# A change to a kernel

A Trainium2 kernel in raw Bass. Each change is traced through the code before it is run; then its result is given, and at the end why.

## The inputs

From the reference program:

~~~python
kernel_name = 'mk_gps_d4_gnn_r32_4ba3d9'
~~~

The reference program's inputs, by name, type and shape:

~~~text
x: float32 [3125, 256]
src: int32 [50000]
dst: int32 [50000]
edge_attr_128: float32 [50000, 128]
edge_type_2: int32 [50000]
L0_gnn_W1: float32 [256, 256]
L0_gnn_att_src1: float32 [4, 64]
L0_gnn_att_dst1: float32 [4, 64]
L0_gnn_b1: float32 [256]
L0_gnn_W2: float32 [256, 256]
L0_gnn_att_src2: float32 [4, 64]
L0_gnn_att_dst2: float32 [4, 64]
L0_gnn_b2: float32 [256]
L0_mix_Wq: float32 [256, 256]
L0_mix_bq: float32 [256]
L0_mix_Wk: float32 [256, 256]
L0_mix_bk: float32 [256]
L0_mix_Wv: float32 [256, 256]
L0_mix_bv: float32 [256]
L0_mix_Wfc: float32 [256, 256]
L0_mix_bfc: float32 [256]
L0_ffn_gate_w: float32 [256, 8]
L0_ffn_gate_b: float32 [8]
L0_ffn_W1: float32 [8, 256, 512]
L0_ffn_b1: float32 [8, 512]
L0_ffn_W2: float32 [8, 512, 256]
L0_ffn_b2: float32 [8, 256]
L1_gnn_W1: float32 [256, 256]
L1_gnn_W2: float32 [256, 256]
L1_mix_w_qkv: float32 [256, 768]
L1_mix_b_qkv: float32 [768]
L1_mix_kln_g: float32 [32]
L1_mix_kln_b: float32 [32]
L1_mix_vln_g: float32 [32]
L1_mix_vln_b: float32 [32]
L1_mix_w1: float32 [256, 256]
L1_mix_b1: float32 [256]
L1_mix_w2: float32 [256, 256]
L1_mix_b2: float32 [256]
L1_ffn_gate_w: float32 [256, 8]
L1_ffn_gate_b: float32 [8]
L1_ffn_w1: float32 [8, 256, 1024]
L1_ffn_b1: float32 [8, 1024]
L1_ffn_w2: float32 [8, 1024, 256]
L1_ffn_b2: float32 [8, 256]
L2_gnn_Wn: float32 [256, 256]
L2_gnn_bn: float32 [256]
L2_gnn_We: float32 [256, 128]
L2_gnn_be: float32 [256]
L2_gnn_attn: float32 [1, 1, 256]
L2_mix_W_qkv: float32 [256, 384]
L2_mix_W_out: float32 [128, 256]
L2_mix_b_out: float32 [256]
L2_ffn_gate_w: float32 [256, 16]
L2_ffn_gate_b: float32 [16]
L2_ffn_w1: float32 [16, 256, 512]
L2_ffn_b1: float32 [16, 512]
L2_ffn_w2: float32 [16, 512, 256]
L2_ffn_b2: float32 [16, 256]
L2_ffn_gamma: float32 [256]
L2_ffn_beta: float32 [256]
L3_gnn_Wk: float32 [2, 256, 256]
L3_gnn_Wq: float32 [2, 256, 256]
L3_gnn_Wv: float32 [2, 256, 256]
L3_gnn_Wa: float32 [2, 256, 256]
L3_gnn_Watt: float32 [2, 32, 2, 8, 8]
L3_gnn_Wmsg: float32 [2, 32, 2, 8, 8]
L3_gnn_pri: float32 [2, 32, 2]
L3_gnn_skip: float32 [2]
L3_mix_w_qkv: float32 [1536, 256]
L3_mix_w_out: float32 [256, 512]
L3_mix_b_out: float32 [256]
L3_ffn_router_w: float32 [8, 256]
L3_ffn_w1: float32 [8, 256, 256]
L3_ffn_b1: float32 [8, 256]
L3_ffn_w2: float32 [8, 256, 256]
L3_ffn_b2: float32 [8, 256]
~~~

## The kernel

This version passes the check below. Parts that the changes do not touch are left out, as marked.

~~~python
from contextlib import ExitStack
import concourse.bass as bass
from concourse import mybir
F32 = mybir.dt.float32
BF16 = mybir.dt.bfloat16
I32 = mybir.dt.int32
U32 = mybir.dt.uint32
ALU = mybir.AluOpType
ACT = mybir.ActivationFunctionType
AX = mybir.AxisListType
N, D, E = 3125, 256, 50000
P = 125
NT = N // P
ER = E // P
EG = 4
TE = 416
# ... lines 17 to 29 left out
def later(i, n=2):
    return not isinstance(i, int) or i >= n
def piped(eng, count, stages, unroll=4):
    first = -(-(max(lag for lag, _ in stages) + unroll) // unroll) * unroll
    def step(i, u):
        for lag, body in stages:
            if not isinstance(i, int) or 0 <= i - lag < count:
                body(i - lag, (u - lag) % unroll)
    for i in range(first):
        step(i, i % unroll)
    last = count // unroll * unroll
    with eng.Fori(first // unroll, last // unroll) as k:
        for u in range(unroll):
            step(unroll * k + u, u)
    for i in range(last, count + max(lag for lag, _ in stages)):
        step(i, i % unroll)
class Core:
# ... lines 47 to 49 left out
    def dram(self, name, shape, dt=F32):
        return self.nc.dram_tensor(name, shape, dt, kind="Internal").ap()
# ... lines 52 to 66 left out
    def sb(self, name, shape, dt=F32):
        return self.ctx.enter_context(self.nc.sbuf_tensor(f"{self.name}_{name}", shape, dt))
    def psum(self, name, shape, dt=F32):
        return self.ctx.enter_context(self.nc.psum_tensor(f"{self.name}_{name}", shape, dt))
    def sem(self, name):
        self.sems.append(self.nc.alloc_semaphore(f"{self.name}_{name}"))
        return self.sems[-1]
# ... lines 74 to 99 left out
def sort_edges(core, keep):
# ... lines 101 to 121 left out
    with Phase(core, "prep") as keep2:
# ... lines 123 to 127 left out
        with Phase(core, "digits") as ph:
# ... lines 129 to 189 left out
            def _(act):
                for i in range(2):
                    act.wait_ge(turned, i + 1)
                    act.copy(rowsb[:, i, :, :], pt[:, :, :]).then_inc(rows_out, 1)
            @block.vector
            def _(v):
# ... lines 196 to 216 left out
                def score(g, b):
                    v.wait_ge(attr_in[b], 16 * (g // 2 + 1) if isinstance(g, int) else 8 * (g - b) + 16)
# ... lines 219 to 221 left out
                    v.tensor_reduce(ee[:, bass.ds(g * G, G)], prod[:, :, :], AX.X, ALU.add)
# ... lines 223 to 225 left out
        with Phase(core, "count") as ph:
# ... lines 227 to 261 left out
            def _(v):
# ... lines 263 to 289 left out
                v.tensor_reduce(bf[:, :], ct[:, :, :], AX.X, ALU.add)
                v.drain()
                v.tensor_scalar(core.e_blk[:, :], bf[:, :], -1.0, None, ALU.add)
        with Phase(core, "place") as ph:
# ... lines 294 to 302 left out
            stage = ph.sb("stage", [P, 4, G, 4], I32)
# ... lines 304 to 321 left out
            def _(pe):
# ... lines 323 to 333 left out
                piped(pe, NGU, [(0, count), (1, look)])
            @block.vector
            def _(v):
# ... lines 337 to 339 left out
                def hots(g, b):
                    v.wait_ge(rows_in[b % 2], 32 * (g // 2 + 1) if isinstance(g, int) else 16 * (g - b % 2 + 2))
                    if later(g, 4):
# ... lines 343 to 357 left out
                def run_on(j):
                    def body(g, b):
                        c = b % 2
                        last = run[:, c, j, :] if j else run[:, 1 - c, G, :]
                        if j == 0:
                            v.wait_ge(delta, g + 1)
                        if j or later(g, 1):
                            v.wait_ge(runs, g * G + j)
                        if j == 0:
                            v.tensor_copy(run[:, c, 0, :], last)
                        v.tensor_tensor(run[:, c, j + 1, :], last, p_delta[:, c, j * NT:(j + 1) * NT], ALU.add).then_inc(runs, 1)
                    return 1, body
                def ranks(g, b):
                    v.drain()
                    v.tensor_reduce(rank[:, b, :], eq[:, b % 2, :, :], AX.X, ALU.add)
                def place(g, b):
# ... lines 374 to 376 left out
                    v.tensor_reduce(posf[:, :], lk[:, :, :], AX.X, ALU.add)
# ... lines 378 to 380 left out
                    if later(g, 4):
                        v.wait_ge(scat[b], G * 16 * (g // 4) if isinstance(g, int) else G * 4 * (g - b))
                    v.tensor_copy(pos[:, b, :], posf2[:, :])
                    v.tensor_copy(stage[:, b, :, :], rec[:, bass.ds(g * G, G), :])
                    v.drain()
                    v.sem_inc(placed, 1)
                piped(v, NGU, [(0, hots)] + [s for j in range(G) for s in (same(j), run_on(j))] + [(0, ranks), (2, place)])
            @block.gpsimd
            def _(gp):
                def scatter(g, b):
                    gp.wait_ge(placed, g + 1)
                    gp.nop(nofuse=True)
                    for j in range(G):
                        gp.indirect_dma_start(recs, bass.IndirectOffsetOnAxis(ap=pos[:, b, j:j + 1].bitcast(U32), axis=0),
                                              stage[:, b, j, :], None).then_inc(scat[b], 16)
# ... lines 396 to 398 left out
    with Phase(core, "cols") as ph:
        R, J = 104, 4
# ... lines 401 to 458 left out
            for i, m in enumerate((row, first, loc)):
                for j in range(J):
                    mm = pe.transpose(pc[:, i, R * j:R * j + R], m[:, j, :], core.ident[0:R, 0:R])
            mm.then_inc(back, 1)
        @block.vector
        def _(v):
            v.memset(ends[:, :], -2.0)
            v.memset(fl[:, :, :], 0.0)
            v.wait_ge(loaded, 16)
            v.tensor_copy(dcol[:, :], rc[:, :, 1]).then_inc(cols, 1)
            v.tensor_copy(core.e_src[:, :], rc[:, :, 0])
            v.tensor_copy(core.e_srct[:, :], rc[:, :, 2])
            v.tensor_copy(core.e_ee[:, :], rc[:, :, 3].bitcast(F32))
            v.wait_ge(turned, 1)
            v.tensor_copy(drow[:, :, :], pt[:, :, :])
            v.drain()
            v.sem_inc(rows, 1)
            v.wait_ge(windows, 48)
            here, before, after = (win[:, i, :, :] for i in range(3))
            v.tensor_tensor(tl[:, 0, :], here[:, :, 0], before[:, :, 0], ALU.is_equal)
            v.tensor_scalar(tl[:, 2, :], here[:, :, 0], 0.0, None, ALU.is_ge)
            v.tensor_tensor(tl[:, 1, :], here[:, :, 127], before[:, :, 0], ALU.not_equal)
            v.tensor_scalar(loc[:, :, :], here, -62.0, 1.0 / P, ALU.add, ALU.mult)
            v.tensor_scalar(real[:, :, :], here, 0.0, None, ALU.is_ge)
            v.tensor_tensor(back_on[:, :, :], here, before[:, :, 0:1].to_broadcast([R, J, 128]), ALU.is_equal)
            v.tensor_tensor(first[:, :, :], here, before, ALU.not_equal)
            v.tensor_tensor(rst[:, 1, :, :], here, after, ALU.not_equal)
            v.drain()
            v.tensor_tensor(tl[:, 0, :], tl[:, 0, :], tl[:, 2, :], ALU.mult)
            v.tensor_scalar(row[:, :, :], loc[:, :, :], ROUND, -ROUND, ALU.add, ALU.add)
            v.tensor_scalar(rst[:, 0, :, :], first[:, :, :], -BIG, None, ALU.mult)
            v.tensor_scalar(rst[:, 1, :, :], rst[:, 1, :, :], -BIG, None, ALU.mult)
            v.drain()
            v.sem_inc(flagged, 1)
            v.tensor_tensor(first[:, :, :], first[:, :, :], real[:, :, :], ALU.mult)
            v.tensor_tensor(back_on[:, :, :], back_on[:, :, :], real[:, :, :], ALU.mult)
            v.scalar_tensor_tensor(out=loc[:, :, :], in0=row[:, :, :], scalar=-float(P), in1=here, op0=ALU.mult, op1=ALU.add)
            v.scalar_tensor_tensor(out=core.t_dst[:, :], in0=here[:, :, 0], scalar=1.0, in1=tl[:, 0, :], op0=ALU.add, op1=ALU.mult)
            v.drain()
            v.scalar_tensor_tensor(out=row[:, :, :], in0=loc[:, :, :], scalar=1.0, in1=real[:, :, :], op0=ALU.add, op1=ALU.mult)
            v.tensor_scalar(core.t_dst[:, :], core.t_dst[:, :], -1.0, None, ALU.add)
            v.drain()
            v.tensor_scalar(loc[:, :, :], row[:, :, :], -1.0, None, ALU.add)
            v.tensor_scalar(real[:, :, :], row[:, :, :], -1.0, float(P) + 1.0, ALU.mult, ALU.add)
            v.drain()
            v.tensor_tensor(real[:, :, :], real[:, :, :], back_on[:, :, :], ALU.mult)
            v.drain()
            v.tensor_tensor(row[:, :, :], loc[:, :, :], real[:, :, :], ALU.add)
            v.tensor_copy(loc16[:, :, :], loc[:, :, :])
            v.drain()
            v.sem_inc(made, 1)
            v.wait_ge(flags_in, 64)
            v.tensor_tensor(core.t_open[:, :], core.t_open[:, :], tl[:, 0, :], ALU.mult)
            for i in range(2):
                v.tensor_scalar(chain_r[:, 2, :, i], fl[:, i, :], -1.0, BIG, ALU.add, ALU.mult)
            v.memset(chain_r[:, 0, :, 0], 0.0)
            v.tensor_scalar(chain_r[:, 0, :, 1], fl[:, 1, :], -BIG, None, ALU.mult)
            v.tensor_scalar(chain_r[:, 1, :, 0], fl[:, 1, :], -BIG, None, ALU.mult)
            v.tensor_scalar(chain_r[:, 1, :, 1], nxt[:, :], -1.0, BIG, ALU.add, ALU.mult)
            v.drain()
            v.sem_inc(chained, 1)
            v.wait_ge(back, 1)
            v.tensor_copy(core.e_row[:, :], pc[:, 0, 0:TE])
            v.tensor_copy(core.e_first[:, :], pc[:, 1, 0:TE])
            v.tensor_copy(core.e_loc[:, :], pc[:, 2, 0:TE])
def blocks_of(core, engine, first, n):
    _, blks = core.nc.values_load_multi_w_load_instructions(
        core.e_blk[0:1, bass.ds(first, n)], engines=[engine], min_val=0, max_val=NT - 1,
        skip_runtime_bounds_check_because="sort_edges counts the blocks up, from 0 to at most NT - 1")
    return blks
def edge_pass(core, name, kind, H, CT, acc, refs, crow, table, idx, look=None):
    nc = core.nc
    NCH, R, HT = TE // CT, CT * H, CT // 2
    W = table.shape[1]
    F = D if kind == "hgt" else 0
    X = F + D
    WO = D + H + (H if kind == "gat" else 0)
    QT = 1 if kind == "ee" else CT // 4
    LT = BF16 if kind == "gat" else F32
    with Phase(core, name) as ph:
# ... lines 539 to 545 stand in the diff
        raw = ph.sb("raw", [128, 2, CT, H])
        x = ph.sb("x", [128, 2, CT, H])
        out = ph.psum("out", [P + 1, 4, 512])
        rows = ph.psum("rows", [R, 512])
        back = ph.psum("back", [128, 512])
        backv = back[:, 0:R].rearrange("p (t h) -> p t h", h=H)
        if kind != "ee":
            hot = ph.sb("hot", [128, 2, CT * 128], LT)
            found = ph.psum("found", [128, 2, 512])
        if kind == "gat":
            sums = ph.sb("sums", [128, CT, H])
            parts = ph.sb("parts", [P, NT, H, 3], BF16)
# ... lines 558 to 568 stand in the diff
        def every(k, b, n, per):
            return per * (k // n + 1) if isinstance(k, int) else per // n * (k - b % n + n)
        @block.gpsimd
        def _(gp):
            def indices(k, b):
                gp.tensor_copy(ix[:, b, :], idx[:, bass.ds(k * CT, CT)]).then_inc(s_ix, 1)
            def gather(k, b):
                if later(k, 4):
                    gp.wait_ge(s_out, CT * (k - 3))
                gp.wait_ge(s_ix, k + 1)
                gp.nop(nofuse=True)
# ... lines 580 to 586 stand in the diff
                if later(k):
                    sp.wait_ge(s_top, k - 1)
                    sp.nop(nofuse=True)
                for i in range(2):
                    sp.dma_start(masks[:, b % 2, i, :], core.resets[i, bass.ds(k * CT, CT), :].unsqueeze(1).to_broadcast([CT, H, 128])
                                 ).then_inc(s_mask[b % 2], 16)
            def load_locs(k, b):
                if later(k):
                    sp.wait_ge(s_found, k - 1)
                sp.dma_start(hot[:, b % 2, :], (core.locrow16 if kind == "gat" else core.locrow)[bass.ds(k * CT * 128, CT * 128)].partition_broadcast(128)).then_inc(s_loc[b % 2], 16)
# ... lines 597 to 607 stand in the diff
                pe.wait_ge(s_hot, k + 1)
                if isinstance(k, int) and k == 0:
                    pe.wait_ge(s_parts, 1)
                if later(k):
                    pe.wait_ge(s_raw, k - 1)
                for j in range(CT):
                    if j % 4 == 0:
                        blks = blocks_of(core, mybir.EngineType.PE, k * CT + j, 4)
                    mm = pe.matmul(found[:, b % 2, j * 3 * H:(j + 1) * 3 * H], hot[0:P, b % 2, 128 * j:128 * j + 128],
                                   parts[:, bass.ds(blks[j % 4], 1), :, :].rearrange("p o h s -> p (o h s)"), start=True, stop=True)
                mm.then_inc(s_found, 1)
            def queries(k, b):
                pe.wait_ge(s_hot, k + 1)
                blks = blocks_of(core, mybir.EngineType.PE, k * CT, CT)
                if later(k, 1):
                    pe.wait_ge(s_prod, k)
                for h in range(2):
                    for j in range(HT):
                        mm = pe.matmul(found[:, h, j * D:j * D + D], hot[0:P, b % 2, 128 * (h * HT + j):128 * (h * HT + j) + 128],
                                       look[:, bass.ds(blks[h * HT + j], 1), :].rearrange("p o c -> p (o c)"), start=True, stop=True)
                mm.then_inc(s_found, 1)
            def turn(k, b):
                pe.wait_ge(s_raw, k + 1)
                if later(k, 1):
                    pe.wait_ge(s_top, k)
                pe.transpose(rows[:, 0:128], raw[:, b % 2, :, :].rearrange("p t h -> p (t h)"), core.ident[:, :]).then_inc(s_rows, 1)
            def turn_back(k, b):
                pe.wait_ge(s_top, k + 1)
                if later(k, 1):
                    pe.wait_ge(s_x, k)
                pe.nop(nofuse=True)
                pe.transpose(back[:, 0:R], top[:, b % 2, :], core.ident[0:R, 0:R]).then_inc(s_back, 1)
            def total(h):
                def body(k, b):
                    if h == 0:
# ... lines 643 to 648 stand in the diff
                        pe.matmul(out[:, t % 4, 0:WO], here[:, b % 2, t, :], g[:, b, t, F:F + WO], start=True, stop=True).then_inc(s_out, 1)
                return body
            if kind == "ee":
                piped(pe, NCH, [(0, turn), (1, total(0)), (0, turn_back), (1, total(1))])
            elif kind == "gat":
                piped(pe, NCH, [(1, turn), (2, total(0)), (1, turn_back), (2, total(1)), (0, find)])
            else:
                piped(pe, NCH, [(2, total(0)), (2, total(1)), (1, turn), (0, queries), (1, turn_back)])
        @block.scalar
        def _(act):
            def one_hot(k, b):
                act.wait_ge(s_loc[b % 2], every(k, b, 2, 16))
                act.activation(hot[:, b % 2, :], hot[:, b % 2, :], ACT.Abs, bias=core.minusp[:, 0:1])
                act.drain()
                act.activation(hot[:, b % 2, :], hot[:, b % 2, :], ACT.Relu, bias=core.ones[:, 0:1], scale=-1.0).then_inc(s_hot, 1)
            def exponent(k, b):
                act.wait_ge(s_x, k + 1)
                to = ex[:, b % 2, :].unsqueeze(2) if kind == "ee" else g[:, b, :, X:X + H]
# ... lines 667 to 678 stand in the diff
            elif kind == "hgt":
                piped(act, NCH, [(3, take(0)), (3, take(1)), (2, exponent), (0, one_hot)])
            else:
                piped(act, NCH, [(1, take(0)), (0, exponent), (1, take(1))])
        @block.vector
        def _(v):
            if kind == "gat":
                v.tensor_copy(parts[:, :, :, 0], look)
                v.drain()
                v.tensor_tensor(left[:, 0, :, :], look, parts[:, :, :, 0], ALU.subtract)
                v.drain()
                v.tensor_copy(parts[:, :, :, 1], left[:, 0, :, :])
                v.drain()
                v.tensor_tensor(left[:, 1, :, :], left[:, 0, :, :], parts[:, :, :, 1], ALU.subtract)
                v.drain()
                v.tensor_copy(parts[:, :, :, 2], left[:, 1, :, :]).then_inc(s_parts, 1)
            v.memset(acc[:, :, 0:WO], 0.0)
            v.drain()
            def score(k, b):
                v.wait_ge(s_g[b], every(k, b, 4, 16 * CT))
                if later(k):
                    v.wait_ge(s_back, k - 1)
                    v.wait_ge(s_x, k - 1)
                r = raw[:, b % 2, :, :]
                if kind == "gat":
                    v.wait_ge(s_found, k + 1)
                    v.tensor_reduce(sums[:, :, :], found[:, b % 2, 0:3 * R].rearrange("p (t h s) -> p t h s", h=H, s=3), AX.X, ALU.add)
                    v.drain()
                    v.tensor_tensor(sums[:, :, :], sums[:, :, :], g[:, b, :, D:D + H], ALU.add)
                    v.drain()
                    v.scalar_tensor_tensor(out=r, in0=sums[:, :, :], scalar=0.2, in1=sums[:, :, :], op0=ALU.mult, op1=ALU.max).then_inc(s_raw, 1)
                elif kind == "ee":
                    e = g[:, b, :, D + 1:D + 2]
                    v.tensor_tensor(e, e, core.e_ee[:, bass.ds(k * CT, CT)].unsqueeze(2), ALU.add)
                    v.drain()
                    v.scalar_tensor_tensor(out=r, in0=e, scalar=0.01, in1=e, op0=ALU.mult, op1=ALU.max).then_inc(s_raw, 1)
                else:
                    v.wait_ge(s_found, k + 1)
                    kw = g[:, b, :, 0:D]
                    v.tensor_tensor(kw, kw, found[:, :, :].rearrange("p h (t c) -> p (h t) c", c=D), ALU.mult).then_inc(s_prod, 1)
                    v.drain()
                    v.tensor_reduce(r, g[:, b, :, 0:D].rearrange("p t (h d) -> p t h d", h=H), AX.X, ALU.add).then_inc(s_raw, 1)
            def scan(k, b):
                v.wait_ge(s_rows, k + 1)
                v.wait_ge(s_mask[b % 2], every(k, b, 2, 32))
                if later(k):
                    v.wait_ge(s_back, k - 1)
                v.tensor_tensor_scan(fwd[:, :], masks[:, b % 2, 0, :], rows[:, 0:128], -BIG, ALU.add, ALU.max)
            def scan_back(k, b):
                v.drain()
                v.tensor_tensor_scan(top[:, b % 2, ::-1], masks[:, b % 2, 1, ::-1], fwd[:, ::-1], -BIG, ALU.add, ALU.max).then_inc(s_top, 1)
            def edges_here(q):
                def body(k, b):
                    if q == 0 and later(k):
                        v.wait_ge(s_out, CT * (k - 1))
                    v.tensor_tensor(here[:, b % 2, 4 * q:4 * q + 4, :], core.iota[:, 0:P + 1].unsqueeze(1).to_broadcast([128, 4, P + 1]),
                                    core.e_row[:, bass.ds(k * CT + 4 * q, 4)].unsqueeze(2).to_broadcast([128, 4, P + 1]), ALU.is_equal
                                    ).then_inc(s_here, 1)
                return body
            def half_here(q):
                def body(k, b):
                    if q == 0 and later(k):
                        v.wait_ge(s_out, CT * (k - 1))
                    ins = v.tensor_tensor(here[:, b % 2, HT * q:HT * q + HT, :], core.iota[:, 0:P + 1].unsqueeze(1).to_broadcast([128, HT, P + 1]),
                                          core.e_row[:, bass.ds(k * CT + HT * q, HT)].unsqueeze(2).to_broadcast([128, HT, P + 1]), ALU.is_equal)
                    if q == 1:
                        ins.then_inc(s_here, 1)
                return body
            def weighed_here(q):
                def body(k, b):
                    if q == 0:
                        v.wait_ge(s_ex, k + 1)
                        if later(k):
                            v.wait_ge(s_out, CT * (k - 1))
                    for t in (2 * q, 2 * q + 1):
                        ins = v.tensor_scalar(here[:, b % 2, t, :], core.iota[:, 0:P + 1], core.e_row[:, bass.ds(k * CT + t, 1)], ex[:, b % 2, t:t + 1],
                                              ALU.is_equal, ALU.mult)
                    if q == 3:
                        ins.then_inc(s_here, 1)
                return body
            def less(k, b):
                v.wait_ge(s_back, k + 1)
                if later(k):
                    v.wait_ge(s_ex, k - 1)
                if kind == "gat":
                    v.tensor_tensor(g[:, b, :, D + H:WO], backv, core.e_first[:, bass.ds(k * CT, CT)].unsqueeze(2).to_broadcast([128, CT, H]), ALU.mult)
                v.tensor_tensor(x[:, b % 2, :, :], raw[:, b % 2, :, :], backv, ALU.subtract).then_inc(s_x, 1)
                v.tensor_copy(refs[:, :, bass.ds(k, 1)].rearrange("r s o -> r (s o)"), top[:, b % 2, 0:128:127])
            def weigh(q):
# ... lines 768 to 775 stand in the diff
                def body(k, b):
                    if t % HT == 0:
                        blks[t:t + HT] = blocks_of(core, mybir.EngineType.DVE, k * CT + t, HT)
                    v.wait_ge(s_staged, CT * k + t + 1)
# ... lines 780 to 786 stand in the diff
                piped(v, NCH, [now(score), add(4), now(scan), add(5), now(scan_back), add(6), now(edges_here(0)), add(7), now(edges_here(1)),
                               add(0), now(less), add(1), now(weigh(0)), add(2), now(weigh(1)), add(3)])
            elif kind == "ee":
                piped(v, NCH, [now(score), add(4), now(scan), add(5), now(scan_back), add(6), now(less), add(7), now(weighed_here(0)), add(0),
                               now(weighed_here(1)), add(1), now(weighed_here(2)), add(2), now(weighed_here(3)), add(3)])
            else:
                piped(v, NCH, [now(score), add(0), now(half_here(0)), now(scan), add(1), now(scan_back), add(2), now(half_here(1)), now(less), add(3), now(weigh(0))])
def edge_join(core, name, H, CT, acc, refs, crow, tops):
    NCH, R, J = TE // CT, CT * H, 4
    WA = D + 2 * H
    WC = WA + (H + 1 if tops else 0)
    with Phase(core, name) as ph:
        rule = ph.sb("rule", [H, 3, 2 * TE])
        vals = ph.sb("vals", [H, 2 * TE])
        fwd = ph.sb("fwd", [H, 2 * TE])
        ref = ph.sb("ref", [H, 2 * TE + 1])
        fac = ph.sb("fac", [H, 2 * TE + 1])
        part = ph.sb("part", [104, J, WC])
        at = ph.sb("at", [104, NT, J])
        hot = ph.sb("hot", [104, 2, J, P])
        off = ph.sb("off", [104, NT])
        keep = ph.sb("keep", [P, 2])
        p_sel = ph.psum("p_sel", [H, 2, 512])
        p_fac = ph.psum("p_fac", [104, 3, J, H])
        p_out = ph.psum("p_out", [P, 2, 512])
        loaded, parts_in, sel, scaled, fac_ready, turned, hot_s, out_s, joined = (
            ph.sem(n) for n in ("loaded", "parts_in", "sel", "scaled", "fac_ready", "turned", "hot", "outs", "joined"))
        block = ph.block()
        @block.sync
        def _(sp):
            for i in range(3):
                sp.dma_start(rule[:, i, :], core.chain[i, :].partition_broadcast(H)).then_inc(loaded, 16)
            for j in range(J):
                sp.dma_start(part[:, j, 0:D + H], crow[104 * j:104 * j + 104, :]).then_inc(parts_in, 16)
        @block.tensor
        def _(pe):
            for s in range(2):
                for j in range(CT):
                    mm = pe.matmul(p_sel[:, s, j * NCH:j * NCH + NCH], core.ident[0:R, j * H:j * H + H], refs[:, s, :], start=True, stop=True)
            mm.then_inc(sel, 1)
            pe.wait_ge(fac_ready, 1)
            for i, (m, o) in enumerate(((fac, 1), (fac, 0)) + (((ref, 0),) if tops else ())):
                for j in range(J):
                    mm = pe.matmul(p_fac[:, i, j, :], m[:, 208 * j + o:208 * j + o + 207:2], core.ident[0:H, 0:H], start=True, stop=True)
            mm.then_inc(turned, 1)
            for t in range(NT):
                pe.wait_ge(hot_s, t + 1)
                if t >= 2:
                    pe.wait_ge(joined, t - 1)
                for j in range(J):
                    mm = pe.matmul(p_out[:, t % 2, 0:WC], hot[:, t % 2, j, :], part[:, j, :], start=(j == 0), stop=(j == J - 1))
                mm.then_inc(out_s, 1)
        @block.scalar
        def _(act):
            act.wait_ge(scaled, 1)
            act.activation(fac[:, 1:], fwd[:, :], ACT.Exp).then_inc(fac_ready, 1)
        @block.vector
        def _(v):
            v.memset(fac[:, 0:1], 0.0)
            v.memset(ref[:, 0:1], 0.0)
            v.tensor_scalar(off[:, :], core.iota[0:104, 0:NT], -float(P), None, ALU.mult)
            v.drain()
            v.tensor_tensor(at[:, :, :], core.t_dst[:, :].unsqueeze(1).to_broadcast([104, NT, J]), off[:, :].unsqueeze(2).to_broadcast([104, NT, J]), ALU.add)
            v.wait_ge(loaded, 48)
            v.wait_ge(sel, 1)
            for s in range(2):
                def woven(a):
                    return a.rearrange("h (k j s) -> h s j k", j=CT, s=2)[:, s, :, :]
                v.tensor_tensor(woven(vals[:, :]), p_sel[:, s, 0:TE].rearrange("h (j k) -> h j k", j=CT), woven(rule[:, 2, :]), ALU.add)
            v.drain()
            v.tensor_tensor_scan(fwd[:, :], rule[:, 0, :], vals[:, :], -BIG, ALU.add, ALU.max)
            v.drain()
            v.tensor_tensor_scan(ref[:, 2 * TE:0:-1], rule[:, 1, ::-1], fwd[:, ::-1], -BIG, ALU.add, ALU.max)
            v.drain()
            v.tensor_tensor(fwd[:, :], vals[:, :], ref[:, 1:], ALU.subtract)
            v.drain()
            v.sem_inc(scaled, 1)
            v.wait_ge(turned, 1)
            v.wait_ge(parts_in, 64)
            for j in range(J):
# ... lines 867 to 900 left out
def edge_sums(core, name, acc, table, idx):
    nc = core.nc
    with Phase(core, name) as ph:
        ix = ph.sb("ix", [128, 8, EG], I32)
# ... lines 905 to 907 left out
        s_ix = ph.sem("ix_ready")
        s_g = [ph.sem(f"g_in{b}") for b in range(4)]
        s_here, s_out, s_added = ph.sem("here"), ph.sem("out"), ph.sem("added")
        block = ph.block()
        @block.gpsimd
        def _(gp):
            def indices(i, b):
                gp.tensor_copy(ix[:, b, :], idx[:, bass.ds(i * EG, EG)]).then_inc(s_ix, 1)
            def gather(i, b):
                if later(i, 4):
                    gp.wait_ge(s_out, EG * (i - 3))
                gp.wait_ge(s_ix, i + 1)
                gp.nop(nofuse=True)
                for j in range(EG):
                    gp.indirect_dma_start(g[:, b % 4, j, :], None, table,
                                          bass.IndirectOffsetOnAxis(ap=ix[:, b, j:j + 1].bitcast(U32), axis=0)).then_inc(s_g[b % 4], 16)
            piped(gp, NG, [(0, indices), (1, gather)], 8)
        @block.tensor
        def _(pe):
            def total(i, b):
                pe.wait_ge(s_here, i + 1)
                pe.wait_ge(s_g[b], 16 * EG * (i // 4 + 1) if isinstance(i, int) else 4 * EG * (i - b + 4))
                for j in range(EG):
                    if later(i, 1):
                        pe.wait_ge(s_added, EG * (i - 1) + j + 1)
                    pe.matmul(out[:, j, 0:D], here[:, b, j, :], g[:, b, j, :], start=True, stop=True).then_inc(s_out, 1)
            piped(pe, NG, [(1, total)])
        @block.vector
        def _(v):
            v.memset(acc[:, :, :], 0.0)
            v.drain()
            def edges_here(i, b):
                if later(i, 4):
# ... lines 941 to 945 left out
            def add_tile(j):
                def add(i, b):
                    if j == 0:
                        blks[:] = blocks_of(core, mybir.EngineType.DVE, i * EG, EG)
                    slot = acc[:, bass.ds(blks[j], 1), :].rearrange("p o c -> p (o c)")
                    v.wait_ge(s_out, EG * i + j + 1)
                    if j or later(i, 1):
                        v.wait_ge(s_added, EG * i + j)
                    v.tensor_tensor(slot, slot, out[:, j, 0:D], ALU.add).then_inc(s_added, 1)
                return 2, add
            piped(v, NG, [(1, edges_here)] + [add_tile(j) for j in range(EG)])
# ... lines 957 to 984 left out
def normalize(core, name, src, dst, G=1, gain=None):
    C = src.shape[2]
    W = C // G
    with Phase(core, name) as ph:
# ... lines 989 to 1001 left out
        def _(v):
# ... lines 1003 to 1010 left out
            else:
                v.tensor_reduce(ve[:, :], s3, AX.X, ALU.add)
# ... lines 1013 to 1018 left out
                for i in range(NT // TQ):
                    v.wait_ge(squared, i + 1)
                    v.tensor_reduce(ve[:, i * TQ * G:(i + 1) * TQ * G], sq[:, i % 2, :, :].rearrange("p t (g c) -> p (t g) c", g=G),
                                    AX.X, ALU.add).then_inc(taken, 1)
# ... lines 1023 to 1047 left out
def project(core, name, src, w, M, use, bias=None, table=None):
    mode, dst = use
    cuts = [(c, min(c + 512, M)) for c in range(0, M, 512)]
    with Phase(core, name) as ph:
# ... lines 1052 to 1062 left out
        def _(pe):
            def turn(t, b):
                pe.wait_ge(s_rows, t + 1)
                if later(t):
# ... lines 1067 to 1070 left out
            def multiply(t, b):
                pe.wait_ge(s_xt, t + 1)
                if later(t):
# ... lines 1074 to 1078 left out
            piped(pe, NT, [(0, turn), (2, multiply)])
        @block.scalar
        def _(act):
            def lay(t, b):
                act.wait_ge(s_turn, t + 1)
                if later(t, 4):
                    act.wait_ge(s_mm, t - 3)
                act.copy(xt[:, b, :, :], ptv[:, b % 2, :, :]).then_inc(s_xt, 1)
            each(act, NT, lay, 4, peel=True)
        @block.vector
        def _(v):
            def stage(t, b):
                if later(t, 4):
# ... lines 1092 to 1096 left out
            def take(t, b):
                v.wait_ge(s_mm, t + 1)
                if mode == "pass" and later(t, 4):
                    v.wait_ge(s_stored[b], 4 * (t - b) if not isinstance(t, int) else 16 * (t // 4))
                if mode == "copy" and bias is None:
                    v.nop(nofuse=True)
# ... lines 1103 to 1116 left out
            piped(v, NT, [(0, stage), (3, take)])
# ... lines 1118 to 1139 left out
def rowvec(core, ph, name, M, *srcs, parts=1):
    r = ph.sb(name, [parts, M])
    pairs, c = [], 0
    for src in srcs:
        m = src.shape[0]
        pairs.append((r[:, c:c + m], src.partition_broadcast(parts)))
# ... lines 1146 to 1156 left out
def attended(core, ph, name, w, b, C, at0, *atts):
    n = len(atts)
    H = C // n
# ... lines 1160 to 1163 left out
    def fold(v):
        for k in range(n):
# ... lines 1166 to 1168 left out
            v.tensor_reduce(w[:, :, at0 + k * H:at0 + k * H + H], tmp[:, :, :].rearrange("p k (h c) -> p k h c", h=H), AX.X, ALU.add)
            v.drain()
            if b is not None:
                v.tensor_tensor(btmp[:, :], b[:, 0:D], at[0:P, :], ALU.mult)
                v.drain()
                v.tensor_reduce(b[:, at0 + k * H:at0 + k * H + H], btmp[:, :].rearrange("p (h c) -> p h c", h=H), AX.X, ALU.add)
                v.drain()
    on_vector(core, f"{name}_fold", fold)
def gat(core, name, src, g, W, att_src, att_dst, b):
    H, CT = 4, 8
    ins = core.ins
    th, crow = core.dram(f"{name}_th", (N, D + H)), core.dram(f"{name}_crow", (TE, D + H))
    with Phase(core, name) as ph:
# ... lines 1182 to 1184 left out
        brow = rowvec(core, ph, "b", D, ins[b], parts=P)
        with Phase(core, f"{name}_w") as pw:
# ... lines 1187 to 1189 left out
            project(core, f"{name}_h", src, w, D + 2 * H, ("copy", g), table=th)
        edge_pass(core, f"{name}_ep", "gat", H, CT, acc, refs, crow, th, core.e_src, look=g[:, :, D + H:D + 2 * H])
        edge_join(core, f"{name}_ej", H, CT, acc, refs, crow, True)
# ... lines 1193 to 1233 left out
def gram(core, name, kv, K, left, right, out, sums=None):
    C = K // 128
    W = kv.shape[2]
    with Phase(core, name) as ph:
# ... lines 1238 to 1243 left out
        def _(pe):
            def product(t, b):
                pe.wait_ge(s_st, t + 1)
                first, end = isinstance(t, int) and t == 0, isinstance(t, int) and t == NT - 1
# ... lines 1248 to 1256 left out
        def _(v):
            def take(t, b):
                if later(t, 4):
# ... lines 1260 to 1310 left out
def column_softmax(core, name, kv, W):
    with Phase(core, name) as ph:
# ... lines 1313 to 1327 left out
        def _(v):
            v.tensor_reduce(top[:, :], kv[:, :, 0:W].rearrange("p t d -> p d t"), AX.X, ALU.max).then_inc(s_v, 1)
            v.wait_ge(s_p, 1)
            v.tensor_reduce(one[:, :], pa[0:W, 0:P], AX.X, ALU.max)
# ... lines 1332 to 1339 left out
def linear_mix(core, name, src, dst, mode, K, W, scale, kv_w, q_t, out_w, kv_b=None, q_b=None, out_b=None, prepare=None, sums=False):
    C = K // 128
    with Phase(core, name) as ph:
        a = ph.sb("a", [128, 2, D])
        cvec = ph.sb("cvec", [P, D])
        with Phase(core, f"{name}_kvs") as pk:
# ... lines 1346 to 1364 left out
            with Phase(core, f"{name}_kv") as pv:
                kv = pv.sb("kv", [P, NT, 2 * K])
                with Phase(core, f"{name}_w") as pw:
                    w = weights(core, pw, "w", 2 * K, kv_w)
                    b = rowvec(core, pw, "b", 2 * K, *kv_b, parts=P) if kv_b is not None else None
                    project(core, f"{name}_project", src, w, 2 * K, ("copy", kv), bias=b)
# ... lines 1371 to 1396 left out
def moe(core, name, x, out, TOP, NE, F, gate_w, gate_b, w1, b1, w2, b2, func, weigh, capacity=None):
    nc, ins = core.nc, core.ins
    TT = (TOP * N + 127 * NE) // 128
    FC = F // 128
# ... lines 1401 to 1403 left out
    with Phase(core, name) as ph:
# ... lines 1405 to 1408 left out
        with Phase(core, f"{name}_route") as pr:
# ... lines 1410 to 1415 left out
            before = pr.sb("before", [P, NT + 1, NE])
# ... lines 1417 to 1419 left out
            kept = pr.sb("kept", [P, NT, TOP])
# ... lines 1421 to 1428 left out
            with Phase(core, f"{name}_gate") as pg:
                gw = weights(core, pg, "gw", NE, gate_w)
                gb = rowvec(core, pg, "gb", NE, gate_b, parts=P) if gate_b is not None else None
                project(core, f"{name}_logits", x, gw, NE, ("copy", lg), bias=gb)
            if weigh != "top logits":
                def less_top(v):
                    v.tensor_reduce(col[:, :, :], lg[:, :, :], AX.X, ALU.max)
# ... lines 1436 to 1439 left out
                def over_sum(v):
                    v.tensor_reduce(col[:, :, :], lg[:, :, :], AX.X, ALU.add)
# ... lines 1442 to 1480 left out
            if weigh == "top logits":
                on_scalar(core, f"{name}_wexp", lambda act: act.activation(w8[:, :, :], w8[:, :, :], ACT.Exp))
                def norm(v):
                    v.tensor_reduce(col[:, :, :], w8[:, :, :], AX.X, ALU.add)
# ... lines 1485 to 1489 left out
            with Phase(core, f"{name}_rank") as pk:
# ... lines 1491 to 1507 left out
                def _(v):
# ... lines 1509 to 1517 left out
                    if capacity is not None:
                        v.tensor_tensor(tmp[:, :, :], rank[:, :, :], oh[:, 0, :, :], ALU.mult)
                        v.drain()
                        v.tensor_reduce(col[:, :, :], tmp[:, :, :], AX.X, ALU.add)
                        v.drain()
                        v.tensor_scalar(kept[:, :, :], col[:, :, :], float(capacity), None, ALU.is_lt)
                        v.drain()
                        v.tensor_tensor(w8[:, :, :], w8[:, :, :], kept[:, :, :], ALU.mult)
# ... lines 1526 to 1529 left out
                    for k in range(TOP):
# ... lines 1531 to 1533 left out
                        v.tensor_reduce(posf[:, :, k:k + 1], tmp[:, :, :], AX.X, ALU.add)
# ... lines 1535 to 1540 left out
                    v.tensor_reduce(bf[:, :], ct[:, :, :], AX.X, ALU.add)
# ... lines 1542 to 1556 left out
        with Phase(core, f"{name}_experts") as pe_:
            xg = pe_.sb("xg", [128, 4, D])
            xt = pe_.sb("xt", [128, 2, 2, 128])
            w1b = pe_.sb("w1b", [128, 4, 2, F])
# ... lines 1561 to 1576 left out
            def _(sp):
                def load(t, b):
                    if later(t, 4):
# ... lines 1580 to 1585 left out
            def w_in(eng, t, b):
                eng.wait_ge(s_w[b], 48 * (t // 4 + 1) if isinstance(t, int) else 12 * (t - b + 4))
            @block.gpsimd
            def _(gp):
                def gather(t, b):
                    if later(t, 4):
# ... lines 1592 to 1594 left out
                for t in range(TT):
                    gather(t, t % 4)
            @block.tensor
            def _(pe):
                def turn(t, b):
                    pe.wait_ge(s_x[b], 16 * (t // 4 + 1) if isinstance(t, int) else 4 * (t - b + 4))
                    if later(t):
# ... lines 1602 to 1605 left out
                def up(t, b):
                    w_in(pe, t, b)
                    pe.wait_ge(s_xt, t + 1)
                    if later(t):
# ... lines 1610 to 1615 left out
                def down(t, b):
                    pe.wait_ge(s_ht, t + 1)
                    if later(t):
# ... lines 1619 to 1622 left out
                piped(pe, TT, [(0, turn), (1, up), (2, down)])
            @block.vector
            def _(v):
                def lay(t, b):
                    v.wait_ge(s_turn, t + 1)
                    if later(t):
                        v.wait_ge(s_up, t - 1)
                    v.tensor_copy(xt[:, b % 2, :, :].rearrange("p k c -> p (k c)"), px[:, b % 2, 0:256]).then_inc(s_xt, 1)
                def result(t, b):
                    v.wait_ge(s_down, t + 1)
                    if later(t, 4):
                        v.wait_ge(s_o[b], 4 * (t - b) if not isinstance(t, int) else 16 * (t // 4))
# ... lines 1635 to 1638 left out
                piped(v, TT, [(0, lay), (2, result)])
            @block.scalar
            def _(act):
                act.dma_start(b2s[:, :, :].rearrange("p e c -> p (e c)"), b2.rearrange("e c -> (e c)").partition_broadcast(128)).then_inc(s_b2, 16)
                def middle(t, b):
                    act.wait_ge(s_up, t + 1)
                    w_in(act, t, b)
                    if later(t):
# ... lines 1647 to 1654 left out
                piped(act, TT, [(0, middle), (2, put)])
                for b in range(4):
                    act.wait_ge(s_o[b], 16 * ((TT - b + 3) // 4))
        with Phase(core, f"{name}_combine") as pc:
# ... lines 1659 to 1664 left out
            def _(gp):
                def gather(t, b):
                    if later(t, 4):
# ... lines 1668 to 1671 left out
                for t in range(NT):
                    gather(t, t % 4)
            @block.vector
            def _(v):
                def add(t, b):
                    v.wait_ge(s_in[b], 16 * TOP * (t // 4 + 1) if isinstance(t, int) else 4 * TOP * (t - b + 4))
# ... lines 1678 to 1687 left out
def add_to(core, name, x, *parts):
    def body(v):
        for p in parts:
# ... lines 1691 to 1711 left out
def layer1(core, x, xn):
# ... lines 1713 to 1715 left out
    with Phase(core, "l1") as ph:
        g = ph.sb("g", [P, NT, D])
        with Phase(core, "l1_w") as pw:
            w = weights(core, pw, "w", D, ins["L1_gnn_W2T"])
            project(core, "l1_rows", xn, w, D, ("copy", g), table=table)
# ... lines 1721 to 1727 left out
        with Phase(core, "l1_gain") as pg:
# ... lines 1729 to 1737 left out
            linear_mix(core, "l1_mix", xn, g, "copy", D, 32, 1.0 / N, ins["L1_mix_kv"], ins["L1_mix_WqT"], None,
# ... lines 1739 to 1741 left out
        with Phase(core, "l1_h") as ph2:
# ... lines 1743 to 1745 left out
            b1 = rowvec(core, ph2, "b1", D, ins["L1_mix_b1"], parts=P)
            b2 = rowvec(core, ph2, "b2", D, ins["L1_mix_b2"], parts=P)
            project(core, "l1_up", g, w, D, ("copy", h), bias=b1)
# ... lines 1749 to 1774 left out
def layer2(core, x, xn):
    ins = core.ins
    normalize(core, "l2_norm", x, xn)
    CT = 8
    table, crow = core.dram("l2_table", (N, D + 2)), core.dram("l2_crow", (TE, D + 1))
    with Phase(core, "l2") as ph:
# ... lines 1781 to 1783 left out
        with Phase(core, "l2_w") as pw:
# ... lines 1785 to 1793 left out
            project(core, "l2_rows", xn, w, D + 2, ("copy", acc), bias=b, table=table)
        edge_pass(core, "l2_ep", "ee", 1, CT, acc, refs, crow, table, core.e_src)
        edge_join(core, "l2_ej", 1, CT, acc, refs, crow, False)
# ... lines 1797 to 1819 left out
def hgt(core, name, l, src, dst):
    ins = core.ins
    H, CT = 32, 4
    table, crow = core.dram(f"{name}_tkm", (N, 2, 2 * D)), core.dram(f"{name}_crow", (TE, D + H))
    with Phase(core, name) as ph:
# ... lines 1825 to 1867 left out
        with Phase(core, f"{name}_edges") as pe:
# ... lines 1869 to 1871 left out
            with Phase(core, f"{name}_q") as pq:
                q = pq.sb("q", [P, NT, D])
                with Phase(core, f"{name}_qw") as pw:
                    w = weights(core, pw, "w", D, ins["L3_gnn_Wq"][l])
                    project(core, f"{name}_qp", src, w, D, ("copy", q))
                edge_pass(core, f"{name}_ep", "hgt", H, CT, acc, refs, crow, table.rearrange("n t c -> (n t) c"), core.e_srct, look=q)
            edge_join(core, f"{name}_ej", H, CT, acc, refs, crow, False)
# ... lines 1879 to 1894 left out
def layer3(core, x, xn):
    ins = core.ins
    normalize(core, "l3_norm", x, xn)
    with Phase(core, "l3") as ph:
        kept = core.dram("l3_x", (N, D))
        move(core, "l3_keep", [(nodes(kept), x[:, :, :])])
        on_vector(core, "l3_copy", lambda v: v.tensor_copy(x[:, :, :], xn[:, :, :]))
        for l in range(2):
            hgt(core, f"l3_hgt{l}", l, x, x)
        g = ph.sb("g", [P, NT, D])
        move(core, "l3_back", [(g[:, :, :], nodes(kept))])
# ... lines 1906 to 1928 left out
def lay_out(i):
# ... lines 1930 to 1945 left out
    put["L1_mix_kv_b"], put["L1_mix_q_b"] = b[256:].copy(), b[:256].copy()
# ... lines 1947 to 1964 left out
def kernel(**inputs):
# ... lines 1966 to 1969 left out
    for name, a in lay_out(inputs).items():
        arrays[f"in_{name}"] = a
        ins[name] = nc.dram_tensor(f"in_{name}", a.shape, mybir.dt.from_np(a.dtype), kind="ExternalInput").ap()
    out = nc.dram_tensor("out", (N, D), F32, kind="ExternalOutput").ap()
    build(nc, ins, out)
    return _run(nc, [arrays], core_ids=[0]).results[0]["out"]
~~~

## The check

Each version is built for the chip and then run in the instruction-level simulator with its race detector on. The run must end, and the outputs must be finite and agree with the reference within bounds. A version can fail by a data race, a semaphore race, a deadlock, NaN or inf, wrong values, a read of memory that it has not written, or a refusal by the build. The simulator fills memory that was never written with NaN and refuses most reads of bytes that still belong to an earlier tile.

## Change 1, to the kernel above

~~~diff
--- before.py
+++ after.py
@@ -539,7 +539,7 @@
         ix = ph.sb("ix", [128, 8, CT], I32)
         g = ph.sb("g", [128, 4, CT, max(F + WO, W)])
         here = ph.sb("here", [128, 2, CT, P + 1])
-        stage = ph.sb("stage", [P + 1, CT, WO])
+        stage = ph.sb("stage", [P + 1, 2, CT, WO])
         masks = ph.sb("masks", [R, 2, 2, 128])
         fwd = ph.sb("fwd", [R, 128])
         top = ph.sb("top", [R, 2, 128])
@@ -558,11 +558,11 @@
             left = ph.sb("left", [P, 2, NT, H])
         if kind == "ee":
             ex = ph.sb("ex", [128, 2, CT])
-        s_ix, s_parts = ph.sem("ix"), ph.sem("parts")
+        s_ix, s_parts, s_last = ph.sem("ix"), ph.sem("parts"), ph.sem("last")
         s_g = [ph.sem(f"g{b}") for b in range(4)]
         s_loc = [ph.sem(f"loc{b}") for b in range(2)]
         s_mask = [ph.sem(f"mask{b}") for b in range(2)]
-        s_kept = [ph.sem(f"kept{b}") for b in range(2)]
+        s_kept = [ph.sem(f"kept{b}") for b in range(4)]
         s_hot, s_found, s_prod, s_raw, s_rows, s_top, s_back, s_x, s_ex, s_msg, s_here, s_out, s_staged, s_added = (
             ph.sem(n) for n in ("hot", "found", "prod", "raw", "rows", "top", "back", "x", "ex", "msg", "here", "out", "staged", "added"))
         block = ph.block()
@@ -580,7 +580,12 @@
                 for j in range(CT):
                     gp.indirect_dma_start(g[:, b % 4, j, 0:W], None, table,
                                           bass.IndirectOffsetOnAxis(ap=ix[:, b, j:j + 1].bitcast(U32), axis=0)).then_inc(s_g[b % 4], 16)
-            piped(gp, NCH, [(0, indices), (1, gather)], 8)
+            def weigh_last(k, b):
+                gp.wait_ge(s_ex, k + 1)
+                gp.nop(nofuse=True)
+                m = g[:, b % 4, CT - 1, F:X].rearrange("p (h d) -> p h d", h=H)
+                gp.tensor_tensor(m, m, g[:, b % 4, CT - 1, X:X + H].unsqueeze(2).to_broadcast([128, H, D // H]), ALU.mult).then_inc(s_last, 1)
+            piped(gp, NCH, [(0, indices), (1, gather)] + ([(4, weigh_last)] if kind == "hgt" else []), 8)
         @block.sync
         def _(sp):
             def load_masks(k, b):
@@ -597,11 +602,11 @@
             def keep(h):
                 def body(k, b):
                     sp.wait_ge(s_staged, CT * k + HT * (h + 1))
-                    sp.dma_start(crow[bass.ds(k * CT + h * HT, HT), :].unsqueeze(0), stage[P:P + 1, h * HT:h * HT + HT, 0:D + H]).then_inc(s_kept[h], 16)
+                    sp.dma_start(crow[bass.ds(k * CT + h * HT, HT), :].unsqueeze(0), stage[P:P + 1, b % 2, h * HT:h * HT + HT, 0:D + H]).then_inc(s_kept[h + 2 * (b % 2)], 16)
                 return body
             piped(sp, NCH, ([(0, load_locs)] if kind != "ee" else []) + [(0, load_masks), (3, keep(0)), (3, keep(1))])
-            for h in range(2):
-                sp.wait_ge(s_kept[h], 16 * NCH)
+            for q in range(4):
+                sp.wait_ge(s_kept[q], 8 * NCH)
         @block.tensor
         def _(pe):
             def find(k, b):
@@ -643,6 +648,8 @@
                         pe.wait_ge(s_here, QT * (k + 1))
                         if kind != "ee":
                             pe.wait_ge(s_msg, QT * (k + 1))
+                        if kind == "hgt":
+                            pe.wait_ge(s_last, k + 1)
                     for t in range(h * HT, h * HT + HT):
                         if later(k, 1) or t >= 4:
                             pe.wait_ge(s_staged, CT * k + t - 3)
@@ -667,12 +674,12 @@
                 act.activation(to, x[:, b % 2, :, :], ACT.Exp).then_inc(s_ex, 1)
             def take(h):
                 def body(k, b):
-                    if later(k, 1):
-                        act.wait_ge(s_kept[h], 16 * k)
-                        act.wait_ge(s_added, CT * (k - 1) + HT * (h + 1))
+                    if later(k):
+                        act.wait_ge(s_kept[h + 2 * (b % 2)], every(k, b, 2, 16) - 16 if isinstance(k, int) else 8 * (k - b % 2))
+                        act.wait_ge(s_added, CT * (k - 2) + HT * (h + 1))
                     for t in range(h * HT, h * HT + HT):
                         act.wait_ge(s_out, CT * k + t + 1)
-                        act.copy(stage[:, t, :], out[:, t % 4, 0:WO]).then_inc(s_staged, 1)
+                        act.copy(stage[:, b % 2, t, :], out[:, t % 4, 0:WO]).then_inc(s_staged, 1)
                 return body
             if kind == "gat":
                 piped(act, NCH, [(3, take(0)), (2, exponent), (3, take(1)), (0, one_hot)])
@@ -768,8 +775,9 @@
                 def body(k, b):
                     if q == 0:
                         v.wait_ge(s_ex, k + 1)
-                    m = g[:, b, 4 * q:4 * q + 4, F:X].rearrange("p g (h d) -> p g h d", h=H)
-                    v.tensor_tensor(m, m, g[:, b, 4 * q:4 * q + 4, X:X + H].unsqueeze(3).to_broadcast([128, 4, H, D // H]), ALU.mult).then_inc(s_msg, 1)
+                    n = 3 if kind == "hgt" else 4
+                    m = g[:, b, 4 * q:4 * q + n, F:X].rearrange("p g (h d) -> p g h d", h=H)
+                    v.tensor_tensor(m, m, g[:, b, 4 * q:4 * q + n, X:X + H].unsqueeze(3).to_broadcast([128, n, H, D // H]), ALU.mult).then_inc(s_msg, 1)
                 return body
             blks = [None] * CT
             def add(t):
@@ -780,7 +788,7 @@
                     if t or later(k, 1):
                         v.wait_ge(s_added, CT * k + t)
                     slot = acc[:, bass.ds(blks[t], 1), 0:WO].rearrange("p o c -> p (o c)")
-                    v.tensor_tensor(slot, slot, stage[0:P, t, :], ALU.add).then_inc(s_added, 1)
+                    v.tensor_tensor(slot, slot, stage[0:P, b % 2, t, :], ALU.add).then_inc(s_added, 1)
                 return (2 if t >= HT and kind != "hgt" else 1), body
             now = lambda body: (0, body)
             if kind == "gat":
~~~

### Trace

1. Inventory, in diff order.
 - `stage` becomes `[P + 1, 2, CT, WO]`.
 - `s_last` is added and `s_kept` grows from 2 to 4.
 - gpsimd gains `weigh_last` at lag 4 for "hgt". It reads and writes `g[:, b % 4, CT - 1, F:X]`, reads `X:X+H`, and increments `s_last`.
 - `keep` reads `stage[P:P+1, b % 2, ...]` and increments `s_kept[h + 2 * (b % 2)]`. The final waits become `8 * NCH` on four semaphores.
 - `total` waits on `s_last` for "hgt".
 - `take` waits from k = 2, on a parity semaphore and on `s_added` of chunk k-2.
 - `weigh` covers 3 columns for "hgt".
 - `add` reads `stage[0:P, b % 2, t, :]`.

2. Space. `stage` grows by CT*WO*4 bytes: gat 8*264*4 = 8448, ee 8*257*4 = 8224, hgt 4*288*4 = 4608. For hgt the visible parts per partition are x and xn 51200, acc 28800, q 25600, g 4*4*544*4 = 34816, here 4032, stage 9216, hot 4096, masks 2048, and the small ones about 3.7 KB. That is roughly 163.5 KB, plus the core tables of about 1.7 KB each. For gat: 51200 + 26400 + 26400 + 33792 + 8064 + 16896 + 4096 = 166848 plus the tables. The Trainium skill's SBUF page gives about 208 KiB usable. Some allocations are left out, so no exact total can be formed; the printed ones leave tens of KB.

3. Slot indices in `piped`. The body gets b = (u - lag) % unroll. For `weigh_last`, unroll is 8 and lag 4: at i = 4, k = 0, b = 0; at i = 11, k = 7, b = 7, slot 3 = 7 % 4. In the loop, i = 8k'+u gives k % 8 = (u-4) % 8, so `b % 4` is the slot that `gather` filled. With maximum lag 4, `first` = ceil(12/8)*8 = 16, the same as before for lag 1 (ceil(9/8)*8). NCH = 416/4 = 104, so `last` = 104, and the tail runs steps 104 to 107, which do weigh_last 100 to 103. All 104 trips occur, each incrementing once.

4. Operands of `weigh_last`. F = 256, X = 512, H = 32, D//H = 8. `m` is [128, 32, 8], and the other input is [128, 32] broadcast to the same shape. Everything is fp32 SBUF starting at partition 0, so the GpSimd ban on PSUM is not touched. Width is max(544, 512) = 544, and X+H = 544 stays in bounds.

5. Are the bytes ready? `weigh_last` waits `s_ex >= k + 1`. `exponent(k)` writes `g[:, b, :, X:X+H]` and increments `s_ex`, after waiting `s_x >= k + 1` from `less(k)`. That follows `score(k)` on the vector queue, which waited for all of `s_g[b]`. So both gathered messages and weights have landed before the multiply. The attached increment on `activation` is a completion signal.

6. Does the new multiply overlap with the vector's? `weigh(0)` takes columns 0:3 with n = 3; the last address is 2*544+511 in the slot, and GpSimd starts at 3*544+256. The written regions are disjoint. The X:X+H columns are only read by both. `s_msg` still rises once per chunk, and QT = CT // 4 = 1, so `QT * (k + 1)` holds. For gat, n = 4 leaves the old operation intact.

7. Does PE read finished data? `total(0)` waits `s_last >= k + 1` before t = 0; column 3 is used only later in the chunk. `s_last` is raised only by one ordered sequence of tensor ops, each of which has to wait on its own chunk's `s_ex`.

8. Reuse of a g slot. `gather(k+4)` waits `s_out >= CT * (k + 1)`, so every matmul of chunk k is finished; those matmuls followed `s_last`. Thus the gather cannot overtake `weigh_last(k)`. In a middle trip at gp step 20, gather(19) writes slot 3 and weigh_last(16) works on slot 0. The next writer of slot 0 is gather(20) at step 21, held for s_out >= 68, i.e. chunk 16 complete. Exponent(20) comes later through `s_g`.

9. Can GpSimd block itself? At step i it issues indices(i), gather(i-1), weigh_last(i-4). Gather(i-1) needs chunk i-5 summed, which needs weigh_last(i-5), issued at step i-1. At i = 5: gather(4) waits s_out >= 4, chunk 0; weigh_last(0) was issued at step 4. Closed, with no slack to spare.

10. Can the other engines block it? weigh_last(0) needs exponent(0), which act does at its step 2, after one_hot(0) and one_hot(1). It needs less(0) in vector step 0, hence turn(0) and turn_back(0) in PE step 1. PE step 1 also does queries(1), needing `s_prod >= 1` from score(0) and `s_hot >= 2`. None needs total(0), which is PE step 2. For chunk k generally, vector step k has add of k-1. That waits take(k-1), total(k-1) in PE step k+1, then weigh_last(k-1) at gp step k+3 behind gather(k+2), which needs only sums through k-2, PE step k. Exponent(k-1) is act step k+1, before take(k-1), and depends on less(k-1). The chain always goes back to earlier chunks. At the end, weigh_last(103) sits in step 107 with no gather before it.

11. The two halves of `stage`. NCH is 52 or 104, both even. Take(0) and take(1) wait for nothing on `s_kept` or `s_added`, and their slots are fresh. Take(2) waits `s_kept[h] >= 32 - 16 = 16` and `s_added >= HT*(h+1)`: exactly keep(0) and the adds of chunk 0's half h. Take(3) waits for 16 on `s_kept[h+2]`. A symbolic k = 17, b = 1 gives 8*(17-1) = 128 = 16*8, for chunks 1,3,...,15: right. The conditional binds over the whole subtraction, so the integer branch alone subtracts 16. Last, k = 103: 16*52 - 16 = 816 = 16*51.

12. Could two DMAs in flight share a `s_kept`? The Trainium skill's DMA page warns about that. keep(k) on a parity semaphore waits `s_staged` for chunk k, and take(k) had first waited for keep(k-2) in full. Only one is outstanding per semaphore. The end wait of 8*NCH equals 16*NCH/2, the full count of each.

13. Do the looser `take` waits expose another buffer? PSUM `out` has four banks: matmul t waits `s_staged >= CT*k + t - 3`, the copy of the prior use, unaffected. `here` is held by `s_out`, `x` by `s_ex`, `raw` by `s_back` and `s_x`, `back` by `s_x`. Chunks on `acc` stay serial through the `s_added` waits. In vector, `add` at lag 1 or 2 with unroll 4 still yields b % 2 = k % 2, and it waits `s_staged`, so it reads the slot `take` filled. Partition 125 is read by the DMA, 0:125 by the adds.

14. Weighing. The riskiest new access is the in-place GpSimd multiply of `g` against the next gather and the matmuls; `pe.wait_ge(s_last, k + 1)` with `gp.wait_ge(s_out, CT * (k - 3))` closes it. The parity counts match at both ends, and the dependence chain has no cycle. What remains is unseen allocation. The forecast is a pass.

Verdict before the run: it passes the check (chance of passing: 88 in 100).

### Result

The version passed the check. It also gave the right result on a Trainium2 chip.

## Why change 1 passed

A near version failed with a semaphore race:

~~~text
SemaphoreRace: Activation (I-4954) waits for semaphore $172 l0_gat1_ep_kept0 >= 16, which can be met by SP (I-3332) (incremented it to 16) and also by SP (I-3342) (incremented it to 32): on hardware the wait may pass after either.
~~~

From that version to this one:

~~~diff
--- before.py
+++ after.py
@@ -563,5 +563,5 @@
         s_loc = [ph.sem(f"loc{b}") for b in range(2)]
         s_mask = [ph.sem(f"mask{b}") for b in range(2)]
-        s_kept = [ph.sem(f"kept{b}") for b in range(2)]
+        s_kept = [ph.sem(f"kept{b}") for b in range(4)]
         s_hot, s_found, s_prod, s_raw, s_rows, s_top, s_back, s_x, s_ex, s_msg, s_here, s_out, s_staged, s_added = (
             ph.sem(n) for n in ("hot", "found", "prod", "raw", "rows", "top", "back", "x", "ex", "msg", "here", "out", "staged", "added"))
@@ -603,9 +603,9 @@
                 def body(k, b):
                     sp.wait_ge(s_staged, CT * k + HT * (h + 1))
-                    sp.dma_start(crow[bass.ds(k * CT + h * HT, HT), :].unsqueeze(0), stage[P:P + 1, b % 2, h * HT:h * HT + HT, 0:D + H]).then_inc(s_kept[h], 16)
+                    sp.dma_start(crow[bass.ds(k * CT + h * HT, HT), :].unsqueeze(0), stage[P:P + 1, b % 2, h * HT:h * HT + HT, 0:D + H]).then_inc(s_kept[h + 2 * (b % 2)], 16)
                 return body
             piped(sp, NCH, ([(0, load_locs)] if kind != "ee" else []) + [(0, load_masks), (3, keep(0)), (3, keep(1))])
-            for h in range(2):
-                sp.wait_ge(s_kept[h], 16 * NCH)
+            for q in range(4):
+                sp.wait_ge(s_kept[q], 8 * NCH)
         @block.tensor
         def _(pe):
@@ -676,5 +676,5 @@
                 def body(k, b):
                     if later(k):
-                        act.wait_ge(s_kept[h], 16 * (k - 1))
+                        act.wait_ge(s_kept[h + 2 * (b % 2)], every(k, b, 2, 16) - 16 if isinstance(k, int) else 8 * (k - b % 2))
                         act.wait_ge(s_added, CT * (k - 2) + HT * (h + 1))
                     for t in range(h * HT, h * HT + HT):
~~~

The easiest place to break is the store of partition `P` of `stage`. With two halves, `take` of chunk k no longer waits for the store of chunk k-1, so the stores of chunks k-2 and k-1 can be in flight together. In the near version both raised `s_kept[h]`, and `take` waited for `16 * (k - 1)`.

The message shows this: an Activation wait on `l0_gat1_ep_kept0 >= 16`, likely `take(0)` of chunk 2, can be met by the SP increment to 16 or by the one to 32. The Trainium skill's DMA page gives the rule: engines finish independently, so two DMAs in flight on one semaphore can fill each other's count. `take` could then overwrite a row still being read. The near version on a chip: not run.

The passing lines close it with `s_kept[h + 2 * (b % 2)]`. Chunks 0 and 1 now count apart. Chunk 2 waits for 32 - 16 = 16 on the even semaphore, which only chunk 0 can have raised. `keep` of chunk k needs `s_staged` from a `take` that already waited for chunk k-2, so each semaphore has one store in flight. The final `8 * NCH` is the full count of NCH/2 stores.

The Pool multiply holds through `s_ex`, `s_last` and the `s_out` wait in `gather`.

The trace in hindsight. The forecast was right. Steps 11 and 12 decided it: step 11 matched the parity counts (16 for chunks 2 and 3, 816 for chunk 103), and step 12 asked whether two stores share a semaphore and found one in flight on each, the very fault of the near version. Step 2 rested on left-out allocations, such as `acc` and the core tables; the pass settles that the space suffices. It also settles that the build accepts the Pool multiply and that the order of steps 9 and 10 does not deadlock in the simulator.

To carry over. When a buffer that a DMA reads is doubled and its reuse wait is loosened by one trip, check that each slot's DMA completions have their own semaphore, or that each increment a wait does not count is ordered after that wait or after the increments it counts, and that every wait, the final one included, has the full count of the DMAs it needs.
